# A change to a kernel

A Trainium2 kernel in raw Bass. Each change is traced through the code before it is run; then its result is given, and at the end why.

## The reference

~~~python
import numpy as np
import jax
import jax.numpy as jnp
def _softmax(x, axis=-1):
    return jax.nn.softmax(x, axis=axis)
def _gelu(x):
    return jax.nn.gelu(x, approximate=True)
def _silu(x):
    return jax.nn.silu(x)
def _sigmoid(x):
    return jax.nn.sigmoid(x)
def _layernorm(x, axis=-1, eps=1e-05):
    m = jnp.mean(x, axis=axis, keepdims=True)
    v = jnp.var(x, axis=axis, keepdims=True)
    return (x - m) / jnp.sqrt(v + eps)
def _scatter_add(tgt, idx, src, axis=0):
    return tgt.at[idx].add(src)
def _segment_sum(src, seg, n):
    return jax.ops.segment_sum(src, seg, n)
kernel_name = 'mk_rec_standalone_d1_rec_r8_b88c2e'
def setup_inputs(seed: int=0):
    np.random.seed(seed)
    _w = jnp.asarray
    def _rec_inputs():
        import jax
        import jax.numpy as jnp
        _rk = jax.random.key(seed)
        r_user = jax.random.randint(jax.random.fold_in(_rk, 1), (2048, 1), 16, 49993, jnp.int32)
        r_item = jnp.stack([jax.random.randint(jax.random.fold_in(jax.random.fold_in(_rk, 2), 0), (2048,), 1, 1000, jnp.int32), jax.random.randint(jax.random.fold_in(jax.random.fold_in(_rk, 2), 1), (2048,), 1, 1000, jnp.int32), jax.random.randint(jax.random.fold_in(jax.random.fold_in(_rk, 2), 2), (2048,), 0, 1000, jnp.int32)], axis=1)
        r_rec_his = jax.random.randint(jax.random.fold_in(_rk, 3), (2048, 200, 3), 0, 1000, jnp.int32)
        return (r_user, r_item, r_rec_his)
    r_user, r_item, r_rec_his = _rec_inputs()
    def _L0_rec_setup():
        import jax, jax.numpy as jnp
        import numpy as np
        B, L = (256, 200)
        D_FEAT = 32
        E = 3 * D_FEAT
        U = 64
        HID_ATT = 36
        H1, H2 = (200, 80)
        V_USER, V_ITEM = (6250, 1000)
        EPS = 1e-08
        def _dice(x, alpha, gamma, beta):
            mean = jnp.mean(x, axis=0, keepdims=True)
            var = jnp.var(x, axis=0, ddof=1, keepdims=True)
            xn = (x - mean) / jnp.sqrt(var + EPS) * gamma + beta
            p = jax.nn.sigmoid(xn)
            return alpha * (1.0 - p) * xn + p * xn
        key = jax.random.key(seed)
        ks = jax.random.split(key, 24)
        f = jax.random.normal
        inp = {'user': jax.random.randint(ks[0], (B, 1), 0, V_USER), 'item': jax.random.randint(ks[1], (B, 3), 0, V_ITEM), 'rec_his': jax.random.randint(ks[2], (B, L, 3), 0, V_ITEM), 'table_user': f(ks[3], (V_USER, U), dtype=jnp.float32) * 0.05, 'table_i1': f(ks[4], (V_ITEM, D_FEAT), dtype=jnp.float32) * 0.05, 'table_i2': f(ks[5], (V_ITEM, D_FEAT), dtype=jnp.float32) * 0.05, 'table_i3': f(ks[6], (V_ITEM, D_FEAT), dtype=jnp.float32) * 0.05, 'w_att1': f(ks[7], (HID_ATT, 4 * E), dtype=jnp.float32) * 0.05, 'b_att1': jnp.zeros((HID_ATT,), jnp.float32), 'w_att2': f(ks[8], (1, HID_ATT), dtype=jnp.float32) * 0.05, 'b_att2': jnp.zeros((1,), jnp.float32), 'w1': f(ks[9], (H1, 2 * E + U), dtype=jnp.float32) * 0.05, 'b1': jnp.zeros((H1,), jnp.float32), 'a1': f(ks[10], (H1,), dtype=jnp.float32) * 0.05, 'g1': jnp.ones((H1,), jnp.float32), 'be1': jnp.zeros((H1,), jnp.float32), 'w2': f(ks[11], (H2, H1), dtype=jnp.float32) * 0.05, 'b2': jnp.zeros((H2,), jnp.float32), 'a2': f(ks[12], (H2,), dtype=jnp.float32) * 0.05, 'g2': jnp.ones((H2,), jnp.float32), 'be2': jnp.zeros((H2,), jnp.float32), 'w3': f(ks[13], (1, H2), dtype=jnp.float32) * 0.05, 'b3': jnp.zeros((1,), jnp.float32)}
        return inp
    _L0_rec_all = _L0_rec_setup()
    _L0_rec_in = {k: v for k, v in _L0_rec_all.items() if k in ('table_user', 'table_i1', 'table_i2', 'table_i3', 'w_att1', 'b_att1', 'w_att2', 'b_att2', 'w1', 'b1', 'a1', 'g1', 'be1', 'w2', 'b2', 'a2', 'g2', 'be2', 'w3', 'b3')}
    del _L0_rec_all
    return {'r_user': r_user, 'r_item': r_item, 'r_rec_his': r_rec_his, 'L0_rec_table_user': _L0_rec_in['table_user'], 'L0_rec_table_i1': _L0_rec_in['table_i1'], 'L0_rec_table_i2': _L0_rec_in['table_i2'], 'L0_rec_table_i3': _L0_rec_in['table_i3'], 'L0_rec_w_att1': _L0_rec_in['w_att1'], 'L0_rec_b_att1': _L0_rec_in['b_att1'], 'L0_rec_w_att2': _L0_rec_in['w_att2'], 'L0_rec_b_att2': _L0_rec_in['b_att2'], 'L0_rec_w1': _L0_rec_in['w1'], 'L0_rec_b1': _L0_rec_in['b1'], 'L0_rec_a1': _L0_rec_in['a1'], 'L0_rec_g1': _L0_rec_in['g1'], 'L0_rec_be1': _L0_rec_in['be1'], 'L0_rec_w2': _L0_rec_in['w2'], 'L0_rec_b2': _L0_rec_in['b2'], 'L0_rec_a2': _L0_rec_in['a2'], 'L0_rec_g2': _L0_rec_in['g2'], 'L0_rec_be2': _L0_rec_in['be2'], 'L0_rec_w3': _L0_rec_in['w3'], 'L0_rec_b3': _L0_rec_in['b3']}
def reference(r_user, r_item, r_rec_his, L0_rec_table_user, L0_rec_table_i1, L0_rec_table_i2, L0_rec_table_i3, L0_rec_w_att1, L0_rec_b_att1, L0_rec_w_att2, L0_rec_b_att2, L0_rec_w1, L0_rec_b1, L0_rec_a1, L0_rec_g1, L0_rec_be1, L0_rec_w2, L0_rec_b2, L0_rec_a2, L0_rec_g2, L0_rec_be2, L0_rec_w3, L0_rec_b3):
    import jax
    import jax.numpy as jnp
    def _L0_rec_ref(user, item, rec_his, table_user, table_i1, table_i2, table_i3, w_att1, b_att1, w_att2, b_att2, w1, b1, a1, g1, be1, w2, b2, a2, g2, be2, w3, b3):
        import jax, jax.numpy as jnp
        import numpy as np
        B, L = (256, 200)
        D_FEAT = 32
        E = 3 * D_FEAT
        U = 64
        HID_ATT = 36
        H1, H2 = (200, 80)
        V_USER, V_ITEM = (6250, 1000)
        EPS = 1e-08
        def _dice(x, alpha, gamma, beta):
            mean = jnp.mean(x, axis=0, keepdims=True)
            var = jnp.var(x, axis=0, ddof=1, keepdims=True)
            xn = (x - mean) / jnp.sqrt(var + EPS) * gamma + beta
            p = jax.nn.sigmoid(xn)
            return alpha * (1.0 - p) * xn + p * xn
        user_emb = table_user[user[:, 0]]
        item_emb = jnp.concatenate([table_i1[item[:, 0]], table_i2[item[:, 1]], table_i3[item[:, 2]]], axis=1)
        ub = jnp.concatenate([table_i1[rec_his[:, :, 0]], table_i2[rec_his[:, :, 1]], table_i3[rec_his[:, :, 2]]], axis=2)
        mask = rec_his[:, :, 0] == 0
        q = jnp.broadcast_to(item_emb[:, None, :], ub.shape)
        att_in = jnp.concatenate([q, ub, q - ub, q * ub], axis=-1)
        h = att_in @ w_att1.T + b_att1
        score = (h @ w_att2.T + b_att2)[..., 0]
        score = jnp.where(mask, 0.0, score)
        browse = jnp.einsum('bl,ble->be', score, ub)
        feat = jnp.concatenate([item_emb, browse, user_emb], axis=-1)
        x = _dice(feat @ w1.T + b1, a1, g1, be1)
        x = _dice(x @ w2.T + b2, a2, g2, be2)
        x = jax.nn.sigmoid(x @ w3.T + b3)
        return x[:, 0]
    y = _L0_rec_ref(r_user, r_item, r_rec_his, L0_rec_table_user, L0_rec_table_i1, L0_rec_table_i2, L0_rec_table_i3, L0_rec_w_att1, L0_rec_b_att1, L0_rec_w_att2, L0_rec_b_att2, L0_rec_w1, L0_rec_b1, L0_rec_a1, L0_rec_g1, L0_rec_be1, L0_rec_w2, L0_rec_b2, L0_rec_a2, L0_rec_g2, L0_rec_be2, L0_rec_w3, L0_rec_b3)
    return y
_drawn_inputs = setup_inputs
def setup_inputs(seed=0):
    import zlib
    import numpy as np
    out = dict(_drawn_inputs(seed))
    spreads = {'L0_rec_b_att1': (0.0, 0.322),
     'L0_rec_b1': (0.0, 0.8),
     'L0_rec_g1': (1.0, 0.2),
     'L0_rec_be1': (0.0, 0.751),
     'L0_rec_b2': (0.0, 0.8),
     'L0_rec_g2': (1.0, 0.6),
     'L0_rec_be2': (0.0, 0.787)}
    factors = {'L0_rec_a1': 7.103, 'L0_rec_a2': 8.0}
    for name, (base, spread) in spreads.items():
        noise = np.random.default_rng([zlib.crc32(name.encode()), seed]).standard_normal(out[name].shape)
        drawn = base * np.exp(spread * noise) if base else spread * noise
        out[name] = jnp.asarray(drawn.astype(out[name].dtype))
    for name, factor in factors.items():
        out[name] = (out[name] * factor).astype(out[name].dtype)
    return out
~~~

## The kernel

This version passes the check below. Parts that the changes do not touch are left out, as marked.

~~~python
from contextlib import ExitStack
import concourse.bass as bass
from concourse import mybir
F32 = mybir.dt.float32
BF16 = mybir.dt.bfloat16
I32 = mybir.dt.int32
U32 = mybir.dt.uint32
ALU = mybir.AluOpType
ACT = mybir.ActivationFunctionType
AX = mybir.AxisListType
FEAT = (1, 2, 0)
def build(nc, r_user, r_item, r_his, table_user, table_i1, table_i2, table_i3, w_att1, b_att1,
          w_att2, b_att2, w1, b1, a1, g1, be1, w2, b2, a2, g2, be2, w3, b3, out):
    B, HIST, NF = r_his.shape
    V, D = table_i1.shape
    VU, DU = table_user.shape
    HID = w_att1.shape[0]
    H1, H2 = w1.shape[0], w2.shape[0]
    tables = (table_i1, table_i2, table_i3)
    E = NF * D
# ... lines 21 to 37 stand in the diff
        def pb(name, shape, dt=F32):
            return ctx.enter_context(nc.psum_tensor(name, shape, dt))
        def sem(name):
            return ctx.enter_context(nc.semaphore(name))
        scoretab = sb("scoretab", [128, 2, HALF // 4, 3, U, 4], BF16)
        scores_f = sb("scores_f", [HJ, HALF // 4, LO, 4])
        scores_b = sb("scores_b", [HJ, HALF // 4, 3, LO, 4], BF16)
# ... lines 45 to 59 stand in the diff
        digit_f = raw[:, :].bitcast(F32)
        digits_b = sb("digits_b", [HALF, 2, HIST * NF], BF16)
        iota_i = sb("iota_i", [POS, HI, 4], I32)
        iota_hi = sb("iota_hi", [POS, HI, 4], BF16)
        iota_lo = sb("iota_lo", [POS, LO, 4], BF16)
        identf = sb("identf", [128, 128])
        identb = sb("identb", [128, 128], BF16)
        table_blk = sb("table_blk", [HJ, LO, NF, D])
        tableT = sb("tableT", [E + 1, LO, HJ])
# ... lines 69 to 89 left out
        w1T = sb("w1T", [E, 3, 2, MH])
        w2_rows = weights_flat[0:H2, 1024:1024 + H1]
        w2T = sb("w2T", [MH, 2, H2])
# ... lines 93 to 107 left out
        sel = pb("sel", [128, 4, 512])
        hiT_ps = pb("hiT_ps", [128, 2, 1024], BF16)
        wsum_ps = pb("wsum_ps", [128, 512])
        misc = pb("misc", [128, 512])
        misc_b = misc[:, :].bitcast(BF16)
        weights_in = sem("weights_in")
        tables_in = sem("tables_in")
# ... lines 115 to 120 left out
        blk_zero = sem("blk_zero")
        const_ready = sem("const_ready")
# ... lines 123 to 127 left out
        raw_f_ready = sem("raw_f_ready")
        digit_step = sem("digit_step")
        digits_b_ready = sem("digits_b_ready")
        keep_ready = sem("keep_ready")
        hi_ready = sem("hi_ready")
        lo_ready = sem("lo_ready")
# ... lines 134 to 140 stand in the diff
        scaled_ready = sem("scaled_ready")
        wsum_full = sem("wsum_full")
        wsum_copied = sem("wsum_copied")
        scoretab_zero = sem("scoretab_zero")
        scores_split = sem("scores_split")
# ... lines 146 to 157 left out
        pool_passed = sem("pool_passed")
        pe_passed = sem("pe_passed")
# ... lines 160 to 179 stand in the diff
        FIRST = 7
        SC_LAG = 3
# ... lines 182 to 184 left out
        def _(sp):
            def await_ge(signal, value):
                sp.wait_ge(signal, value)
                if not isinstance(value, int):
                    sp.sem_inc(sp_passed, 1)
# ... lines 190 to 193 left out
            for j in range(NF):
                sp.dma_start(wa[:, :, j, :], wsrc[:, :, FEAT[j], :]).then_inc(weights_in, 16)
            sp.wait_ge(attw_ready, 1)
            sp.dma_start(w2col[0:HID, E:E + 1], w_att2.rearrange("o h -> h o")).then_inc(weights_in, 16)
            sp.dma_start(wd[0:HID, E:E + 1], b_att1.rearrange("(h o) -> h o", o=1)).then_inc(weights_in, 16)
            sp.dma_start(wd[HID:HID + 1, E:E + 1], b_att2.rearrange("(h o) -> h o", o=1)).then_inc(weights_in, 16)
# ... lines 200 to 221 stand in the diff
            def collect_sums(t, w):
                k = 4 * t + w
                await_ge(wsum_copied, 8 * k + 8)
                if not (isinstance(k, int) and k < 1):
                    await_ge(weightsum_in, NF * 16 * k)
# ... lines 227 to 233 stand in the diff
            def tile(t, last=False):
                load_rows(2 * t + 1)
                if not (isinstance(t, int) and t == 0):
# ... lines 237 to 255 left out
        def _(pool):
            n_step = [0]
            def await_ge(signal, value):
                pool.wait_ge(signal, value)
                if not isinstance(value, int):
                    pool.sem_inc(pool_passed, 1)
            def chain(ins):
                n_step[0] += 1
                ins.then_inc(pool_step, 1)
# ... lines 265 to 287 stand in the diff
                await_ge(ids_ready, 1 if isinstance(t, int) else 2 * t)
                for j in range(NF):
# ... lines 290 to 299 left out
            def split(t, n):
                k = t * STEPS + n
                hb, q0, p2 = n // 8, (n % 8) * 4, n % 2
                if n in (0, 8):
                    await_ge(keep_ready, (2 * t + hb + 1) * 2)
# ... lines 305 to 323 stand in the diff
                await_ge(scores_step, 2 * k + 1)
                pool.tensor_tensor(full, full, part[0], ALU.subtract).then_inc(scores_step, 1)
                await_ge(scores_step, 2 * k + 2)
# ... lines 327 to 335 stand in the diff
                    make_digits(2 * t + 1)
                if n == 3 and not last:
                    await_ge(misc_full, item_read(t))
                    gather_items(t + 1)
                if n == 4:
                    if not (isinstance(t, int) and t == 0):
                        await_ge(misc_full, misc_before(t, 4) + 1)
# ... lines 343 to 354 left out
            def item_read(t):
                return ITEM0 if isinstance(t, int) and t == 0 else misc_before(t - 1, 16) + 1
            chain(pool.memset(identf[:, :], 0.0))
# ... lines 358 to 367 stand in the diff
                src = item_ids[:, :, FEAT[c]] if c < NF else user_ids[:, :]
                if c == NF:
                    await_ge(user_ids_in, 16)
                chain(pool.tensor_copy(ids_raw[:, :], src))
                chain(pool.tensor_scalar(ids_neg[:, :], ids_raw[:, :], 0.0, float(rows), ALU.is_lt, ALU.mult))
                chain(pool.tensor_tensor(ids_f[:, :], ids_raw[:, :], ids_neg[:, :], ALU.add))
                chain(pool.tensor_scalar(ids_u[:, :, c], ids_f[:, :], 0.0, float(rows - 1), ALU.max, ALU.min))
            make_digits(0)
# ... lines 376 to 383 stand in the diff
                for n in range(2, STEPS + 2):
                    step(t + n // STEPS, n % STEPS)
            for n in range(2, STEPS):
                step(TILES - 1, n, last=True)
        @block.tensor
        def _(pe):
            def await_ge(signal, value):
                pe.wait_ge(signal, value)
                if not isinstance(value, int):
                    pe.sem_inc(pe_passed, 1)
            def hi_columns(s4, q, c):
                return onehot_hi[:, s4, q * HJ * 4 + c:q * HJ * 4 + c + 127 * 4 + 1:4]
# ... lines 396 to 401 stand in the diff
                    q = (s % 2) * 2 + c // 4
                    mm = pe.transpose(hiT_ps[:, s % 2, c * POS:(c + 1) * POS], hi_columns((s // 2) % 4, q, c % 4),
                                      identb[0:POS, 0:POS])
                mm.then_inc(hiT_full, 1)
            def read_scores(t, s):
                k = t * SLOTS + s
                pe.wait_ge(hiT_copied, k + 1)
# ... lines 409 to 421 stand in the diff
                n = s // 2
                pe.wait_ge(scaled_ready, t * STEPS + n + 1)
                if not (isinstance(k, int) and k < 1):
# ... lines 425 to 432 left out
            def task(what, seq, t):
# ... lines 434 to 436 left out
                if name == "attw":
                    await_ge(attw_ready, 3)
                    pe.matmul(misc[0:E, 0:1], wa[:, 0, :, :].rearrange("p j e -> p (j e)"), w2col[0:HID, E:E + 1],
                              start=True, stop=True)
                    pe.matmul(misc[0:E, 1:2], wa[:, 3, :, :].rearrange("p j e -> p (j e)"), w2col[0:HID, E:E + 1],
# ... lines 442 to 449 stand in the diff
                elif name == "w1T":
                    await_ge(small_in, 16 * N_SMALL)
# ... lines 452 to 473 left out
                elif name == "item":
                    await_ge(item_rows_in, (t + 1) * (NF * 16))
                    mm = pe.transpose(misc[0:E, 0:TILE], item_rows[:, :, :].rearrange("p j e -> p (j e)"),
                                      identf[:, :])
                elif name == "query":
                    if isinstance(t, int) and t == 0:
                        await_ge(mapq_ready, 1)
# ... lines 481 to 488 stand in the diff
                    for lo in range(LO):
                        mm = pe.matmul(misc[0:E, 0:TILE].rearrange("p (w b) -> p w b", w=4),
                                       table_blk[:, lo, :, :].rearrange("p j e -> p (j e)"),
                                       weightsum[0:HJ, :, lo, :], start=(lo == 0), stop=(lo == LO - 1))
                elif name == "userT":
                    await_ge(user_rows_in, (t + 1) * 16)
# ... lines 495 to 503 left out
            def slot(t, s, last=False):
# ... lines 505 to 518 left out
                if s >= SC_LAG:
                    add_scores(t, s - SC_LAG)
# ... lines 521 to 526 stand in the diff
            for s in range(FIRST):
                slot(0, s)
# ... lines 529 to 550 left out
        def _(act):
# ... lines 552 to 587 left out
            def task(what, seq, t):
                act.wait_ge(misc_full, seq + 1)
                name = what if isinstance(what, str) else what[0]
                if name == "attw":
                    act.activation(vcol[:, :], misc[0:E, 0:2], ACT.Copy).then_inc(vcol_ready, 1)
                    act.activation(mapq[0:E, E:E + 1], misc[0:E, 0:1], ACT.Copy)
# ... lines 594 to 601 stand in the diff
                    ins = act.activation(w1T[0:DU, 2, :, :].rearrange("p m h -> p (m h)"), misc[0:DU, 0:2 * MH], ACT.Copy)
                elif name == "w2T":
                    ins = act.activation(w2T[:, :, :].rearrange("p m h -> p (m h)"), misc[0:MH, 0:2 * H2], ACT.Copy)
                elif name == "digit":
                    kind, hb = what[1], what[2]
                    for j in range(NF):
                        ins = act.activation(
# ... lines 609 to 614 stand in the diff
                        act.wait_ge(item_kept, t)
                    ins = act.activation(item_now[0:E, :], misc[0:E, 0:TILE], ACT.Copy)
                elif name == "query":
                    ins = act.activation(queryT[:, :], misc[0:E + 1, 0:TILE], ACT.Copy)
                elif name == "scoretab":
# ... lines 620 to 629 stand in the diff
                    ins = act.activation(userT[:, :], misc[0:DU, 0:TILE], ACT.Copy)
                elif name == "layer1":
                    for m in range(2):
# ... lines 633 to 639 stand in the diff
                    copy_hiT(t + 1, 0)
                if s in in_slot:
                    what = in_slot[s]
# ... lines 643 to 651 left out
                elif not (isinstance(t, int) and t == 0):
                    copy_sums(t - 1, s - SC_LAG + SLOTS)
            act.wait_ge(blk_zero, 2)
# ... lines 655 to 660 stand in the diff
            with act.Fori(0, TILES - 1) as t:
                for s in range(FIRST, SLOTS + FIRST):
# ... lines 663 to 692 left out
            for q in range(4):
                act.wait_ge(head_full, 4 + q + 1)
                act.activation(probs[:, q * 512:(q + 1) * 512], sel[0:1, q, :], ACT.Sigmoid,
# ... lines 696 to 704 stand in the diff
                    elif n == 0:
# ... lines 706 to 766 stand in the diff
            dve.tensor_tensor(flat[0], flat[0], flat[2], ALU.add).then_inc(attw_ready, 1)
            dve.wait_ge(vcol_ready, 1)
            dve.wait_ge(const_ready, 1)
            dve.tensor_scalar(mapq[0:E, 0:E], identf[0:E, 0:E], vcol[:, 1:2], None, ALU.mult).then_inc(mapq_ready, 1)
            for hb in range(2):
# ... lines 772 to 779 stand in the diff
                for n in range(2, STEPS + 2):
                    step(t + n // STEPS, n % STEPS)
# ... lines 782 to 784 left out
            def chain(ins):
                tail_n[0] += 1
                ins.then_inc(dve_tail_pre, 1)
                dve.wait_ge(dve_tail_pre, tail_n[0])
# ... lines 789 to 839 left out
    rows = inputs["r_user"].shape[0]
# ... lines 841 to 844 left out
~~~

## The check

Each version is built for the chip and then run in the instruction-level simulator with its race detector on. The run must end, and the outputs must be finite and agree with the reference within bounds. A version can fail by a data race, a semaphore race, a deadlock, NaN or inf, wrong values, a read of memory that it has not written, or a refusal by the build. The simulator fills memory that was never written with NaN and refuses most reads of bytes that still belong to an earlier tile.

## Change 1, to the kernel above

~~~diff
--- before.py
+++ after.py
@@ -21,17 +21,19 @@
     EPS = 1e-8
     ROUND = 1.5 * 2.0 ** 23
     POS = HIST // 2
-    HI, LO = 42, 24
-    HJ, U = NF * HI, NF * LO
+    HI, LO = 40, 25
+    MID = LO // 2
+    FAR = 2.0 ** 100
+    HB = HI + 2
+    HJ, U = NF * HB, NF * LO
     TILE, HALF = 128, 64
     TILES = B // TILE
     STEPS = 16
     SLOTS = 32
     QUADS = HALF // 2
     MH = H1 // 2
-    assert HI * LO >= V and HJ <= 128 and STEPS * 8 == TILE and 2 * POS == HIST
-    FULL_HI = V // LO
-    REST = V - FULL_HI * LO
+    ROUNDS = ((0, 7), (7, 13), (13, 19), (19, 25))
+    assert HI * LO == V and HJ <= 126 and STEPS * 8 == TILE and 2 * POS == HIST
     with ExitStack() as ctx:
         def sb(name, shape, dt=F32):
             return ctx.enter_context(nc.sbuf_tensor(name, shape, dt))
@@ -45,15 +47,19 @@
         wsum_ring = sb("wsum_ring", [128, 2, U, TILE // 4])
         weightsum = sb("weightsum", [128, 4, LO, TILE // 4])
         onehot_hi = sb("onehot_hi", [POS, 4, 4 * HJ * 4 + 8], BF16)
-        onehot_lo = sb("onehot_lo", [POS, 4, 4, NF, LO, 4], BF16)
+        onehot_lo = sb("onehot_lo", [POS, 2, 4, NF, LO, 4], BF16)
         scaled_lo = sb("scaled_lo", [POS, 2, 4, 3, U, 4], BF16)
         hiT = sb("hiT", [128, 2, 8 * POS + 128 - POS], BF16)
-        picked = sb("picked", [POS, 2, 2, 4, U])
-        score = sb("score", [POS, 2, 4, 4])
+        score_j = sb("score_j", [POS, 2, 4, 4, NF])
+        score_2 = sb("score_2", [POS, 4, 4])
+        score = sb("score", [POS, 4, 4])
         score_m = sb("score_m", [POS, 4, 4])
         score_r = sb("score_r", [POS, 4, 4])
         parts = sb("parts", [POS, 2, 4, 3, 4], BF16)
         digits = sb("digits", [POS, 2, 2, QUADS, NF, 4], BF16)
+        lo_terms = sb("lo_terms", [POS, 2, QUADS, NF, 2, 4], BF16)
+        far_rows = sb("far_rows", [HI, 3, LO], BF16)
+        far = sb("far", [128, U], BF16)
         keep = sb("keep", [POS, 2, QUADS, 4])
         raw = sb("raw", [HALF, HIST * NF], I32)
         raw_f = sb("raw_f", [HALF, HIST * NF])
@@ -134,7 +140,11 @@
         hiT_full = sem("hiT_full")
         hiT_copied = sem("hiT_copied")
         sel_full = sem("sel_full")
-        picked_ready = sem("picked_ready")
+        lo_rows_ready = sem("lo_rows_ready")
+        lo_terms_ready = sem("lo_terms_ready")
+        far_made = sem("far_made")
+        far_in = sem("far_in")
+        far_zero = sem("far_zero")
         score_ready = sem("score_ready")
         split_step = sem("split_step")
         parts_ready = sem("parts_ready")
@@ -160,20 +170,22 @@
         sp_passed = sem("sp_passed")
         item_kept = sem("item_kept")
         out_done = sem("out_done")
-        prologue = (["attw"] + [("tableT", i) for i in range(6)] + ["w1T", "w1uT", "w2T"]
-                    + [("digit", 0, 0), ("digit", 1, 0), "item", "query"] + [("scoretab", r, 0) for r in range(3)])
+        def hi_rows(s4):
+            return onehot_hi[:, s4, 0:4 * HJ * 4].rearrange("p (g v c) -> p g v c", v=HB, c=4)
+        prologue = (["attw"] + [("tableT", i) for i in range(7)] + ["w1T", "w1uT", "w2T"]
+                    + [("digit", 0, 0), ("digit", 1, 0), "item", "query"] + [("scoretab", r, 0) for r in range(4)])
         DIGITS0 = prologue.index(("digit", 1, 0)) + 1
         ITEM0 = prologue.index("item") + 1
         FIN = ["userT", "finish", "layer1"]
-        in_slot = {0: ("scoretab", 0, 1), 1: ("scoretab", 1, 1), 2: ("scoretab", 2, 1),
+        in_slot = {0: ("scoretab", 0, 1), 1: ("scoretab", 1, 1), 2: ("scoretab", 2, 1), 3: ("scoretab", 3, 1),
                    4: "userT", 5: "finish", 6: "layer1", 7: ("digit", 0, 1), 8: ("digit", 1, 1),
-                   16: "item", 17: "query", 18: ("scoretab", 0, 0), 19: ("scoretab", 1, 0), 20: ("scoretab", 2, 0),
+                   16: "item", 17: "query", 18: ("scoretab", 0, 0), 19: ("scoretab", 1, 0), 20: ("scoretab", 2, 0), 21: ("scoretab", 3, 0),
                    23: ("digit", 0, 0), 24: ("digit", 1, 0)}
         order = sorted(in_slot)
         PER_TILE = len(order)
         def misc_before(t, slot):
             k = order.index(slot)
-            if isinstance(t, int) and t == 0 and slot < 3:
+            if isinstance(t, int) and t == 0 and slot < 4:
                 return len(prologue) + k
             return t * PER_TILE + (len(prologue) - len(FIN) + k)
         N_SMALL = 2 * NF + 1 + 3 + 8
@@ -200,22 +212,25 @@
             sp.wait_ge(blk_zero, 1)
             for j in range(NF):
                 src = tables[FEAT[j]]
-                sp.dma_start(table_blk[j * HI:j * HI + FULL_HI, :, j, :],
-                             src[0:FULL_HI * LO, :].rearrange("(h l) e -> h l e", l=LO)).then_inc(tables_in, 16)
-                sp.dma_start(table_blk[j * HI + FULL_HI:j * HI + FULL_HI + 1, 0:REST, j, :],
-                             src[FULL_HI * LO:V, :].rearrange("(h l) e -> h l e", l=REST)).then_inc(tables_in, 16)
+                sp.dma_start(table_blk[j * HB:j * HB + HI, :, j, :],
+                             src.rearrange("(h l) e -> h l e", l=LO)).then_inc(tables_in, 16)
+            sp.wait_ge(far_made, 3)
+            for j in range(NF):
+                c = slice(j * LO, (j + 1) * LO)
+                sp.dma_start(far[j * HB:j * HB + HI, c], far_rows[:, 0, :]).then_inc(far_in, 16)
+                sp.dma_start(far[j * HB + HI:(j + 1) * HB, c], far_rows[0:1, 1:3, :]).then_inc(far_in, 16)
             def load_rows(h):
                 await_ge(digits_b_ready, 2 * h)
                 sp.dma_start(raw[:, :], his_rows[bass.ds(h * HALF, HALF), :]).then_inc(raw_in, 16)
             def place_scores(t, hb):
                 g = 2 * t + hb
-                await_ge(scores_split, 3 * g + 3)
+                await_ge(scores_split, 4 * g + 4)
                 if isinstance(g, int) and g < 2:
                     sp.wait_ge(scoretab_zero, hb + 1)
                 else:
                     await_ge(sel_full, 16 * g - 16)
                 for j in range(NF):
-                    r = slice(j * HI, (j + 1) * HI)
+                    r = slice(j * HB, j * HB + HI)
                     sp.dma_start(scoretab[r, hb, :, :, j * LO:(j + 1) * LO, :].rearrange("p q k l b -> p (q k) (l b)"),
                                  scores_b[r, :, :, :, :].rearrange("p q k l b -> p (q k) (l b)")
                                  ).then_inc(scoretab_in, 16)
@@ -227,7 +242,7 @@
                 if w == 0 and not (isinstance(t, int) and t == 0):
                     await_ge(misc_full, misc_before(t, 5) + 1)
                 for j in range(NF):
-                    r = slice(j * HI, (j + 1) * HI)
+                    r = slice(j * HB, (j + 1) * HB)
                     sp.dma_start(weightsum[r, w, :, :].rearrange("p l b -> p (l b)"),
                                  wsum_ring[r, w % 2, j * LO:(j + 1) * LO, :].rearrange("p l b -> p (l b)")
                                  ).then_inc(weightsum_in, 16)
@@ -265,23 +280,24 @@
                 pool.wait_ge(pool_step, n_step[0])
             def make_digits(h):
                 await_ge(raw_in, (h + 1) * 16)
-                pool.tensor_copy(raw_f[:, :], raw[:, :]).then_inc(raw_f_ready, 1)
+                pool.tensor_scalar(raw_f[:, :], raw[:, :], -float(MID), None, ALU.add).then_inc(raw_f_ready, 1)
                 await_ge(raw_f_ready, h + 1)
-                pool.tensor_scalar(digit_f, raw_f[:, :], 1.0 / LO, -(LO - 1) / 2 / LO, ALU.mult, ALU.add
-                                   ).then_inc(digit_step, 1)
+                pool.tensor_scalar(digit_f, raw_f[:, :], 1.0 / LO, ROUND, ALU.mult, ALU.add).then_inc(digit_step, 1)
                 await_ge(digit_step, 2 * h + 1)
-                pool.tensor_scalar(digit_f, digit_f, ROUND, None, ALU.add).then_inc(digit_step, 1)
+                pool.tensor_scalar(digits_b[:, 1, :], digit_f, -ROUND, None, ALU.add).then_inc(digits_b_ready, 1)
+                await_ge(digits_b_ready, 2 * h + 1)
+                pool.tensor_scalar(digit_f, digit_f, -ROUND, float(LO), ALU.add, ALU.mult).then_inc(digit_step, 1)
                 await_ge(digit_step, 2 * h + 2)
-                pool.tensor_scalar(digits_b[:, 1, :], digit_f, -ROUND, float(LO), ALU.add, ALU.mult
-                                   ).then_inc(digits_b_ready, 1)
-                await_ge(digits_b_ready, 2 * h + 1)
-                pool.tensor_tensor(digits_b[:, 0, :], raw_f[:, :], digits_b[:, 1, :], ALU.subtract
-                                   ).then_inc(digits_b_ready, 1)
+                pool.tensor_tensor(digits_b[:, 0, :], raw_f[:, :], digit_f, ALU.subtract).then_inc(digits_b_ready, 1)
             def make_keep(n, hb):
                 d = [digits[:, hb, k, :, NF - 1, :] for k in range(2)]
+                lo = digits[:, hb, 0, :, :, :].rearrange("p q j c -> p (q j) c")
+                pool.tensor_tensor(lo_terms[:, hb, :, :, 1, :].rearrange("p q j c -> p (q j) c"), lo, lo, ALU.mult
+                                   ).then_inc(lo_terms_ready, 1)
                 pool.tensor_tensor(keep[:, hb, :, :], d[0], d[1], ALU.add).then_inc(keep_ready, 1)
                 await_ge(keep_ready, 2 * n + 1)
-                pool.tensor_scalar(keep[:, hb, :, :], keep[:, hb, :, :], 0.0, None, ALU.is_gt).then_inc(keep_ready, 1)
+                pool.tensor_scalar(keep[:, hb, :, :], keep[:, hb, :, :], -float(MID), None, ALU.is_gt
+                                   ).then_inc(keep_ready, 1)
             def gather_items(t):
                 pool.tensor_copy(ids_now[:, 0:NF], ids_u[:, bass.ds(t, 1), 0:NF].rearrange("p o f -> p (o f)")
                                  ).then_inc(ids_ready, 1)
@@ -305,19 +321,25 @@
                 pool.wait_ge(score_ready, 2 * k + 2)
                 if not (isinstance(k, int) and k < 2):
                     pool.wait_ge(scaled_ready, k - 1)
-                sc, kp = score[:, p2, :, :], keep[:, hb, q0:q0 + 4, :]
-                pool.tensor_tensor(score_m[:, :, :], sc, kp, ALU.mult)
-                pool.tensor_tensor(parts[:, p2, :, 0, :], sc, kp, ALU.mult).then_inc(split_step, 1)
-                pool.wait_ge(split_step, 2 * k + 1)
+                kp = keep[:, hb, q0:q0 + 4, :]
+                pool.tensor_tensor(score_2[:, :, :], score_j[:, p2, :, :, 0], score_j[:, p2, :, :, 1], ALU.add
+                                   ).then_inc(split_step, 1)
+                pool.wait_ge(split_step, 4 * k + 1)
+                pool.tensor_tensor(score[:, :, :], score_2[:, :, :], score_j[:, p2, :, :, 2], ALU.add
+                                   ).then_inc(split_step, 1)
+                pool.wait_ge(split_step, 4 * k + 2)
+                pool.tensor_tensor(score_m[:, :, :], score[:, :, :], kp, ALU.mult)
+                pool.tensor_tensor(parts[:, p2, :, 0, :], score[:, :, :], kp, ALU.mult).then_inc(split_step, 1)
+                pool.wait_ge(split_step, 4 * k + 3)
                 pool.tensor_tensor(score_r[:, :, :], score_m[:, :, :], parts[:, p2, :, 0, :], ALU.subtract)
                 pool.tensor_tensor(parts[:, p2, :, 1, :], score_m[:, :, :], parts[:, p2, :, 0, :], ALU.subtract
                                    ).then_inc(split_step, 1)
-                pool.wait_ge(split_step, 2 * k + 2)
+                pool.wait_ge(split_step, 4 * k + 4)
                 pool.tensor_tensor(parts[:, p2, :, 2, :], score_r[:, :, :], parts[:, p2, :, 1, :], ALU.subtract
                                    ).then_inc(parts_ready, 1)
             def split_scores(copied, g, r):
-                k = 3 * g + r
-                lo = slice(8 * r, 8 * r + 8)
+                k = 4 * g + r
+                lo = slice(*ROUNDS[r])
                 full, part = scores_f[:, :, lo, :], [scores_b[:, :, i, lo, :] for i in range(3)]
                 await_ge(misc_copied, copied)
                 pool.tensor_tensor(part[1], full, part[0], ALU.subtract).then_inc(scores_step, 1)
@@ -327,9 +349,9 @@
                 pool.tensor_tensor(part[2], full, part[1], ALU.subtract).then_inc(scores_split, 1)
             def step(t, n, last=False):
                 split(t, n)
-                if n in (1, 2, 3):
+                if n in (1, 2, 3, 4):
                     split_scores(misc_before(t, n - 1) + 1, 2 * t + 1, n - 1)
-                if n in (10, 11, 12) and not last:
+                if n in (10, 11, 12, 13) and not last:
                     split_scores(misc_before(t, n + 8) + 1, 2 * t + 2, n - 10)
                 if n == 0:
                     await_ge(misc_full, digit_read(t, 0))
@@ -358,10 +380,15 @@
             chain(pool.affine_select(out=identf[:, :], in_=identf[:, :], compare_op=ALU.not_equal, fill=1.0,
                                      base=0, pattern=[[-1, 128]], channel_multiplier=1))
             pool.tensor_copy(identb[:, :], identf[:, :]).then_inc(const_ready, 1)
-            chain(pool.iota(iota_i[:, :, :], pattern=[[LO, HI], [0, 4]], base=0, channel_multiplier=0))
+            chain(pool.iota(iota_i[:, :, :], pattern=[[1, HI], [0, 4]], base=0, channel_multiplier=0))
             chain(pool.tensor_copy(iota_hi[:, :, :], iota_i[:, :, :]))
-            chain(pool.iota(iota_i[:, 0:LO, :], pattern=[[1, LO], [0, 4]], base=0, channel_multiplier=0))
-            pool.tensor_copy(iota_lo[:, :, :], iota_i[:, 0:LO, :]).then_inc(const_ready, 1)
+            chain(pool.iota(iota_i[:, 0:LO, :], pattern=[[1, LO], [0, 4]], base=-MID, channel_multiplier=0))
+            chain(pool.tensor_copy(iota_lo[:, :, :], iota_i[:, 0:LO, :]))
+            column = iota_lo[0:HI, :, 0]
+            chain(pool.tensor_tensor(far_rows[:, 0, :], column, column, ALU.mult))
+            pool.tensor_scalar(far_rows[:, 0, :], far_rows[:, 0, :], -FAR, None, ALU.mult).then_inc(far_made, 1)
+            pool.tensor_scalar(far_rows[:, 1, :], column, 2.0 * FAR, None, ALU.mult).then_inc(far_made, 1)
+            pool.sem_inc(const_ready, 1)
             await_ge(item_ids_in, 16)
             for c in range(NF + 1):
                 rows = V if c < NF else VU
@@ -376,8 +403,8 @@
             gather_items(0)
             await_ge(misc_copied, DIGITS0)
             make_keep(0, 0)
-            for r in range(3):
-                split_scores(len(prologue) - 2 + r, 0, r)
+            for r in range(4):
+                split_scores(len(prologue) - 3 + r, 0, r)
             for n in range(2):
                 step(0, n)
             with pool.Fori(0, TILES - 1) as t:
@@ -396,6 +423,7 @@
             def transpose_hi(t, s):
                 k = t * SLOTS + s
                 pe.wait_ge(hi_ready, t * STEPS + s // 2 + 1)
+                pe.wait_ge(lo_rows_ready, t * STEPS + s // 2 + 1)
                 if not (isinstance(k, int) and k < 2):
                     pe.wait_ge(hiT_copied, k - 1)
                 for c in range(8):
@@ -409,13 +437,15 @@
                 if s in (0, 16):
                     pe.wait_ge(scoretab_in, (2 * t + s // 16 + 1) * (NF * 16))
                 if not (isinstance(k, int) and k < 2):
-                    pe.wait_ge(picked_ready, k - 1)
+                    pe.wait_ge(score_ready, k - 1)
                 for c in range(8):
                     b = (s % 16) * 4 + c // 2
+                    o = sel[:, 2 * (s % 2) + c // 4, (c % 4) * U:(c % 4 + 1) * U]
+                    rows = hiT[0:HJ, s % 2, c * POS:c * POS + 128]
+                    pe.matmul(o, rows, far[0:HJ, :], start=True, stop=False)
                     for i in range(3):
-                        mm = pe.matmul(sel[:, 2 * (s % 2) + c // 4, (c % 4) * U:(c % 4 + 1) * U],
-                                       hiT[0:HJ, s % 2, c * POS:c * POS + 128],
-                                       scoretab[0:HJ, s // 16, b // 4, i, :, b % 4], start=(i == 0), stop=(i == 2))
+                        mm = pe.matmul(o, rows, scoretab[0:HJ, s // 16, b // 4, i, :, b % 4],
+                                       start=False, stop=(i == 2))
                 mm.then_inc(sel_full, 1)
             def add_scores(t, s):
                 k = t * SLOTS + s
@@ -442,8 +472,8 @@
                               start=True, stop=True)
                     mm = pe.matmul(misc[0:E + 1, 2:E + 3], w2col[:, :], wd[:, :], start=True, stop=True)
                 elif name == "tableT":
-                    await_ge(tables_in, 2 * NF * 16)
-                    for i in range(4):
+                    await_ge(tables_in, NF * 16)
+                    for i in range(min(4, LO - 4 * what[1])):
                         lo = what[1] * 4 + i
                         mm = pe.transpose(misc[0:E, i * HJ:(i + 1) * HJ],
                                           table_blk[:, lo, :, :].rearrange("p j e -> p (j e)"), identf[0:HJ, 0:HJ])
@@ -481,8 +511,8 @@
                     mm = pe.matmul(misc[0:E + 1, 0:TILE], mapq[:, :], item_now[:, :], start=True, stop=True)
                 elif name == "scoretab":
                     r, hb = what[1], what[2]
-                    for i in range(8):
-                        mm = pe.matmul(misc[0:HJ, i * HALF:(i + 1) * HALF], tableT[:, 8 * r + i, :],
+                    for i, lo in enumerate(range(*ROUNDS[r])):
+                        mm = pe.matmul(misc[0:HJ, i * HALF:(i + 1) * HALF], tableT[:, lo, :],
                                        queryT[:, hb * HALF:(hb + 1) * HALF], start=True, stop=True)
                 elif name == "finish":
                     await_ge(weightsum_in, (t + 1) * (4 * NF * 16))
@@ -521,6 +551,7 @@
                 elif not (isinstance(t, int) and t == 0):
                     add_scores(t - 1, s - SC_LAG + SLOTS)
             pe.wait_ge(const_ready, 1)
+            pe.wait_ge(far_in, 2 * NF * 16)
             for seq, what in enumerate(prologue):
                 task(what, seq, 0)
             transpose_hi(0, 0)
@@ -594,8 +625,9 @@
                     ins = act.activation(mapq[E:E + 1, :], misc[E:E + 1, 2:E + 3], ACT.Copy)
                 elif name == "tableT":
                     i = what[1]
-                    ins = act.activation(tableT[0:E, 4 * i:4 * i + 4, :].rearrange("p l h -> p (l h)"),
-                                         misc[0:E, 0:4 * HJ], ACT.Copy)
+                    w = min(4, LO - 4 * i)
+                    ins = act.activation(tableT[0:E, 4 * i:4 * i + w, :].rearrange("p l h -> p (l h)"),
+                                         misc[0:E, 0:w * HJ], ACT.Copy)
                 elif name == "w1T":
                     ins = act.activation(w1T[:, 0:2, :, :].rearrange("p g m h -> p (g m h)"), misc[0:E, 0:4 * MH], ACT.Copy)
                 elif name == "w1uT":
@@ -609,6 +641,11 @@
                             digits[:, hb, kind, :, j, :].rearrange("p q (b c) -> p c q b", c=2),
                             misc_b[0:POS, 2 * j * HALF:(2 * j + 2) * HALF].rearrange("p (c q b) -> p c q b", c=2, b=2),
                             ACT.Copy)
+                        if kind == 0:
+                            ins = act.activation(
+                                lo_terms[:, hb, :, j, 0, :].rearrange("p q (b c) -> p c q b", c=2),
+                                misc_b[0:POS, 2 * j * HALF:(2 * j + 2) * HALF].rearrange("p (c q b) -> p c q b", c=2, b=2),
+                                ACT.Copy)
                 elif name == "item":
                     if not (isinstance(t, int) and t == 0):
                         act.activation(item_last[:, :], item_now[0:E, :], ACT.Copy).then_inc(item_kept, 1)
@@ -620,10 +657,10 @@
                     r, hb = what[1], what[2]
                     if r == 0 and not (isinstance(t, int) and t == 0 and hb == 0):
                         act.wait_ge(scoretab_in, (2 * t + hb) * (NF * 16))
-                    src = misc[0:HJ, :].rearrange("p (l q b) -> p l q b", l=8, b=4)
-                    act.activation(scores_f[:, :, 8 * r:8 * r + 8, :].rearrange("p q l b -> p l q b"), src, ACT.Copy)
-                    ins = act.activation(scores_b[:, :, 0, 8 * r:8 * r + 8, :].rearrange("p q l b -> p l q b"), src,
-                                         ACT.Copy)
+                    l0, l1 = ROUNDS[r]
+                    src = misc[0:HJ, 0:(l1 - l0) * HALF].rearrange("p (l q b) -> p l q b", l=l1 - l0, b=4)
+                    act.activation(scores_f[:, :, l0:l1, :].rearrange("p q l b -> p l q b"), src, ACT.Copy)
+                    ins = act.activation(scores_b[:, :, 0, l0:l1, :].rearrange("p q l b -> p l q b"), src, ACT.Copy)
                 elif name == "finish":
                     ins = act.activation(browseT[:, :], misc[0:E, 0:TILE], ACT.Copy)
                 elif name == "userT":
@@ -633,7 +670,21 @@
                         ins = act.activation(x1[:, m, bass.ds(t * TILE, TILE)], misc[0:MH, m * TILE:(m + 1) * TILE],
                                              ACT.Identity, bias=par1[:, 0, m:m + 1])
                 ins.then_inc(misc_copied, 1)
+            def lo_rows(t, n):
+                k = t * STEPS + n
+                hb, q0 = n // 8, (n % 8) * 4
+                if n in (0, 8):
+                    act.wait_ge(lo_terms_ready, 2 * t + hb + 1)
+                if not (isinstance(k, int) and k < 4):
+                    act.wait_ge(wsum_full, 2 * k - 6)
+                act.activation(hi_rows(n % 4)[:, :, HI:HB, :].rearrange("p g v c -> p g (v c)"),
+                               lo_terms[:, hb, q0:q0 + 4, :, :, :].rearrange("p q j s c -> p (q j) (s c)"), ACT.Copy
+                               ).then_inc(lo_rows_ready, 1)
             def slot(t, s, last=False):
+                if s % 2 and s < SLOTS - 3:
+                    lo_rows(t, s // 2 + 2)
+                elif s % 2 and not last:
+                    lo_rows(t + 1, s // 2 + 2 - STEPS)
                 if s < SLOTS - 1:
                     copy_hiT(t, s + 1)
                 elif not last:
@@ -655,6 +706,8 @@
             for seq, what in enumerate(prologue):
                 task(what, seq, 0)
             act.wait_ge(small_in, 16 * N_SMALL)
+            lo_rows(0, 0)
+            lo_rows(0, 1)
             copy_hiT(0, 0)
             for s in range(FIRST):
                 slot(0, s)
@@ -696,9 +749,9 @@
                                bias=b3s[:, :]).then_inc(head_copied, 1)
         @block.vector
         def _(dve):
-            def onehots(t, n):
+            def onehot(t, n, kind):
                 k = t * STEPS + n
-                hb, q0, s4 = n // 8, (n % 8) * 4, n % 4
+                hb, q0 = n // 8, (n % 8) * 4
                 if n in (0, 8):
                     if isinstance(t, int) and t == 0 and n == 0:
                         dve.wait_ge(misc_copied, DIGITS0)
@@ -706,61 +759,66 @@
                         dve.wait_ge(misc_copied, misc_before(t - 1, 24) + 1)
                     else:
                         dve.wait_ge(misc_copied, misc_before(t, 8) + 1)
-                if not (isinstance(k, int) and k < 4):
-                    dve.wait_ge(wsum_full, 2 * k - 6)
-                for kind, dst, iota, size, done in (
-                        (1, onehot_hi[:, s4, 0:4 * HJ * 4].rearrange("p (q v c) -> p q v c", v=HI, c=4), iota_hi, HI, hi_ready),
-                        (0, onehot_lo[:, s4, :, :, :, :].rearrange("p q j v c -> p (q j) v c"), iota_lo, LO, lo_ready)):
-                    src = digits[:, hb, kind, q0:q0 + 4, :, :].rearrange("p q j c -> p (q j) c")
-                    dve.tensor_tensor(dst,
-                                      src.unsqueeze(2).to_broadcast([POS, 4 * NF, size, 4]),
-                                      iota[:, :, :].unsqueeze(1).to_broadcast([POS, 4 * NF, size, 4]),
-                                      ALU.is_equal).then_inc(done, 1)
+                src = digits[:, hb, kind, q0:q0 + 4, :, :]
+                if kind == 1:
+                    if not (isinstance(k, int) and k < 4):
+                        dve.wait_ge(wsum_full, 2 * k - 6)
+                    dve.tensor_tensor(hi_rows(n % 4)[:, :, 0:HI, :],
+                                      src.rearrange("p q j c -> p (q j) c").unsqueeze(2)
+                                      .to_broadcast([POS, 4 * NF, HI, 4]),
+                                      iota_hi[:, :, :].unsqueeze(1).to_broadcast([POS, 4 * NF, HI, 4]),
+                                      ALU.is_equal).then_inc(hi_ready, 1)
+                else:
+                    if not (isinstance(k, int) and k < 2):
+                        dve.wait_ge(scaled_ready, k - 1)
+                    dve.tensor_tensor(onehot_lo[:, n % 2, :, :, :, :].rearrange("p q j v c -> p (q j) v c"),
+                                      src.rearrange("p q j c -> p (q j) c").unsqueeze(2)
+                                      .to_broadcast([POS, 4 * NF, LO, 4]),
+                                      iota_lo[:, :, :].unsqueeze(1).to_broadcast([POS, 4 * NF, LO, 4]),
+                                      ALU.is_equal).then_inc(lo_ready, 1)
             def pick(t, s):
                 k = t * SLOTS + s
                 n = s // 2
                 q0 = (s % 2) * 2
                 dve.wait_ge(sel_full, k + 1)
-                dve.wait_ge(lo_ready, t * STEPS + n + 1)
-                dve.tensor_tensor(picked[:, s % 2, :, :, :],
-                                  sel[0:POS, 2 * (s % 2):2 * (s % 2) + 2, 0:4 * U].rearrange("p q (c u) -> p q c u", c=4),
-                                  onehot_lo[:, n % 4, q0:q0 + 2, :, :, :].rearrange("p q j v c -> p q c (j v)"),
-                                  ALU.mult).then_inc(picked_ready, 1)
-                dve.wait_ge(picked_ready, k + 1)
-                dve.tensor_reduce(score[:, n % 2, q0:q0 + 2, :].rearrange("p q c -> p (q c)"),
-                                  picked[:, s % 2, :, :, :].rearrange("p q c u -> p (q c) u"), AX.X, ALU.add
-                                  ).then_inc(score_ready, 1)
+                dve.tensor_reduce(score_j[:, n % 2, q0:q0 + 2, :, :].rearrange("p q c j -> p q (c j)"),
+                                  sel[0:POS, 2 * (s % 2):2 * (s % 2) + 2, 0:4 * U].rearrange("p q (c v) -> p q c v", v=LO),
+                                  AX.X, ALU.max).then_inc(score_ready, 1)
             def scale(t, n):
                 k = t * STEPS + n
+                dve.wait_ge(lo_ready, k + 1)
                 dve.wait_ge(parts_ready, k + 1)
                 if not (isinstance(k, int) and k < 2):
                     dve.wait_ge(wsum_full, 2 * k - 2)
-                for q in range(4):
+                for i in range(3):
                     ins = dve.tensor_tensor(
-                        scaled_lo[:, n % 2, q, :, :, :],
-                        onehot_lo[:, n % 4, q, :, :, :].rearrange("p j v c -> p (j v) c").unsqueeze(1)
-                        .to_broadcast([POS, 3, U, 4]),
-                        parts[:, n % 2, q, :, :].unsqueeze(2).to_broadcast([POS, 3, U, 4]), ALU.mult)
+                        scaled_lo[:, n % 2, :, i, :, :],
+                        onehot_lo[:, n % 2, :, :, :, :].rearrange("p q j v c -> p q (j v) c"),
+                        parts[:, n % 2, :, i, :].unsqueeze(2).to_broadcast([POS, 4, U, 4]), ALU.mult)
                 ins.then_inc(scaled_ready, 1)
             def step(t, n, last=False):
                 pick(t, 2 * n)
                 pick(t, 2 * n + 1)
-                if n < STEPS - 2:
-                    onehots(t, n + 2)
-                elif not last:
-                    onehots(t + 1, n + 2 - STEPS)
+                for ahead, kind in ((2, 1), (1, 0)):
+                    if n < STEPS - ahead:
+                        onehot(t, n + ahead, kind)
+                    elif not last:
+                        onehot(t + 1, n + ahead - STEPS, kind)
                 scale(t, n)
             dve.memset(w2col[:, :], 0.0).then_inc(dve_tail_pre, 1)
             dve.memset(wd[:, :], 0.0).then_inc(dve_tail_pre, 1)
             dve.wait_ge(dve_tail_pre, 2)
             dve.memset(w2col[:, E:E + 1], 1.0).then_inc(attw_ready, 1)
             dve.memset(table_blk[:, :, :, :], 0.0).then_inc(blk_zero, 1)
+            dve.memset(far[:, :], 0.0).then_inc(far_zero, 1)
+            dve.wait_ge(far_zero, 1)
+            dve.memset(far_rows[:, 2, :], -FAR).then_inc(far_made, 1)
             dve.memset(hiT[:, :, 8 * POS:], 0.0).then_inc(dve_tail_pre, 1)
             dve.memset(onehot_hi[:, :, 4 * HJ * 4:], 0.0).then_inc(dve_tail_pre, 1)
             dve.memset(tableT[E:E + 1, :, :], 0.0).then_inc(dve_tail_pre, 1)
             dve.memset(item_now[E:E + 1, :], 1.0)
             dve.wait_ge(dve_tail_pre, 5)
-            dve.memset(tableT[E:E + 1, :, (NF - 1) * HI:NF * HI], 1.0).then_inc(blk_zero, 1)
+            dve.memset(tableT[E:E + 1, :, (NF - 1) * HB:NF * HB], 1.0).then_inc(blk_zero, 1)
             dve.wait_ge(weights_in, (NF + 3) * 16)
             flat = [wa[:, a, :, :].rearrange("p j e -> p (j e)") for a in range(4)]
             dve.tensor_tensor(wd[0:HID, 0:E], flat[1], flat[2], ALU.subtract).then_inc(attw_ready, 1)
@@ -772,8 +830,9 @@
                 dve.memset(scoretab[:, hb, :, :, :, :].rearrange("p q k u b -> p (q k u b)").bitcast(F32), 0.0
                            ).then_inc(scoretab_zero, 1)
             dve.wait_ge(const_ready, 2)
-            onehots(0, 0)
-            onehots(0, 1)
+            onehot(0, 0, 1)
+            onehot(0, 1, 1)
+            onehot(0, 0, 0)
             for n in range(2):
                 step(0, n)
             with dve.Fori(0, TILES - 1) as t:
~~~

### Trace

1. Hunks in order.
- Constants: HI 42→40, LO 24→25, MID=12, FAR=2^100, HB=42, HJ=126, U=75, ROUNDS.
- Buffers: `onehot_lo` 4→2 slots. `picked` goes. `score_j`, `score_2`, `lo_terms`, `far_rows`, `far` arrive.
- Semaphores: `picked_ready` goes. `lo_rows_ready`, `lo_terms_ready`, `far_made`, `far_in`, `far_zero` arrive.
- Schedule: seven `tableT` tasks and four `scoretab` rounds.
- SP: whole-table DMAs, six `far` DMAs, strides HB, `scores_split` 4 per half.
- Pool: centred digits, squares in `make_keep`, score sum over features, 4 `split_step` per step, four rounds, `far_rows`, `const_ready` by `sem_inc`.
- PE: waits on `lo_rows_ready` and `far_in`, a `far` matmul before the three score matmuls, slot freed by `score_ready`.
- ACT: partial `tableT` copy, `lo_terms`, `lo_rows`, rounds.
- DVE: split `onehot`, `pick` as a max, `scale` over parts, extra memsets.

2. Digits. raw-12 lies in -12..987; divided by 25 it is -0.48..39.48, which ROUND rounds to 0..39 with lo in -12..12. Is an id ever halfway? No, 0.48 < 0.5. `iota_hi` counts 0..39 and `iota_lo` starts at -12. Only raw 0 gives hi+lo = -12, so `is_gt` -12 masks that id alone. `digit_f` is rewritten in place after `await_ge(digits_b_ready, 2 * h + 1)`. Its last reader gives 2h+2, which `load_rows` awaits before refilling `raw`.

3. The far trick. The active hi row gives -FAR·lo², row 40 gives d·2FAR·lo, row 41 gives d²·(-FAR): together -FAR(lo-d)². Are operands exact in bf16? Squares reach 144, integers up to 256 fit, and FAR is a power of two. At lo=d the sum is exactly 0, so three score parts add onto 0. Elsewhere it is at most -2^100 and at least -576·2^100, below fp32 overflow. `far` is block diagonal, so the max over each feature's 25 columns is that feature's score, and the Pool adds three. `scoretab` rows 40 and 41 stay zero, since `place_scores` writes `j * HB` to `j * HB + HI` only.

4. Accumulation flags. `start=True` clears the bank's bits over the written quadrants, per the Trainium skill's PSUM page. Chunk c+1's far matmul clears after chunk c's group is closed, so no open sum is lost. Columns: 4·75=300 ≤ 512. Misc: 4·126=504, 7·64=448. All fit one bank.

5. Extra rows in the weighted sum. Do rows 40 and 41, now d and d², spoil `finish`? `weightsum` copies them finite, and `table_blk` there is zero from the memset behind `blk_zero`, so they contribute 0. The last `hi_columns` slice ends at 3·504+3+509 = 2024, the width of `onehot_hi`; the pad stays zeroed.

6. Making `far`. DVE: `far` memset, `wait_ge(far_zero, 1)`, then a `far_made` increment. Pool adds two after chained inputs. SP waits 3, the total, so every writer is done. PE waits `far_in` 96 = 6·16. The second DMA has destination [2,25] and source [1,2,25]: 50 elements each, partition in dim 0 on both sides. Whether the builder wants equal rank is not shown; nothing printed refuses it.

7. `const_ready`. `sem_inc` is a sequencer instruction; can it fire early? The `iota_lo` copy and the following product are chained with waits on `pool_step`, issued after the `identb` copy. All cores finish earlier shares before later ones, so the value 1 comes first from `identb`. DVE's wait for 2 follows both iotas.

8. `lo_rows`. Slots s=1,3,..27 give n=2..15; 29 and 31 give the next tile's 0 and 1; the prologue gives 0 and 1. Reuse of `onehot_hi[n%4]` waits `wsum_full` 2k-6, the count after slot 2(k-4)+1. Can ACT at slot 2n-3 deadlock? The needed add of slot 2n-7 occurs in PE slot 2n-4, which needs `copy_hiT` 2n-4 (ACT slot 2n-5) and sums copy 2n-8 (ACT slot 2n-5). Both are earlier. For k=4 it is PE slot 4 before ACT slot 5. It closes.

9. `lo_terms`. ACT writes term 0, Pool term 1, ACT reads both behind `lo_terms_ready`. The prologue `make_keep(0, 0)` follows `misc_copied` DIGITS0, which also covers ACT's own write. Overwrite: `lo_rows(t,7)` is at ACT slot 11, the next digit task at 23; for the other half, slot 27 against slot 7 of the next tile. PE has waited on `lo_rows_ready` past those rows by its slots 23 and 7, before it raises the `misc_full` that ACT's digit task waits on. The calls of `make_keep` in the loop are left out. ACT slot 13 needs one from Pool step ≤ 6 and slot 29 one from step ≤ 14; the digit tasks are at slots 8 and 24, which leaves room.

10. DVE. Step m issues hi(m+2) and lo(m+1). The lo buffer (m+1)%2 was read by scale(m-1), and the wait is `scaled_ready` m, already reached. `scale(m)` waits `lo_ready` m+1; step m-1 or the initial `onehot(0, 0, 0)` gave it. Is `digits` overwritten at ACT slot 23 before lo(7) is read? Lo(7) is in DVE step 6, and PE slot 23 has waited on `hi_ready` of later steps. Closed. Operand shapes are [100,4,75,4], with three free dims.

11. `score_j` slot n%2: pick n+2 follows scale(n), which waited `parts_ready` n+1, after the Pool's reads. The PE's `score_ready` k-1 means pick k-2 has finished, freeing the two banks. `split_step` is raised four times per step (score_2, score, part 0, part 1), matching waits 4k+1..4k+4. `score_2` and `score` are rewritten only after their reads were waited on.

12. Rounds. The prologue ends with four scoretab tasks; the first leaves `misc_copied` at len-3, matching `len(prologue) - 3 + r`. Steps 1..4 map to slots 0..3 and steps 10..13 to 18..21. `misc_before` at t=0 treats slots below 4 as before FIN, which is right. `scores_split` 4g+4 matches. The reuse of `scores_f` waits on `scoretab_in` of the previous half.

13. Space, bytes per partition. Growth: scoretab 2304, scores 640, wsum_ring 768, weightsum 512, scaled_lo 576, lo_terms 3072, far pair 300, score buffers about 450, tables 888. Savings: onehot_lo 4416, picked 4608. Net is about 0.5 KiB; the total cannot be formed.

14. Weighing. No printed line yields a fault. The riskiest new access is ACT's write of rows 40 and 41 into `onehot_hi` beside DVE's write. The bytes are disjoint; `wait_ge(lo_rows_ready, ...)` orders the transposes and `wsum_full` 2k-6 orders the reuse. Residual risks are the rank of the small DMA and the unprinted place of `make_keep`. The forecast is that the run should end with matching values.

Verdict before the run: it passes the check (chance of passing: 77 in 100).

### Result

The version passed the check.

## Why change 1 passed

A near version gave wrong values:

~~~text
output 0 (2048,): relative error 3.980e-02 (under 2e-2 is asked for); farthest at (1067,): 0.7705094814300537 for 0.6697753667831421
~~~

From that version to this one:

~~~diff
--- before.py
+++ after.py
@@ -819,5 +819,5 @@
             dve.memset(item_now[E:E + 1, :], 1.0)
             dve.wait_ge(dve_tail_pre, 5)
-            dve.memset(tableT[E:E + 1, :, (NF - 1) * HI:NF * HI], 1.0).then_inc(blk_zero, 1)
+            dve.memset(tableT[E:E + 1, :, (NF - 1) * HB:NF * HB], 1.0).then_inc(blk_zero, 1)
             dve.wait_ge(weights_in, (NF + 3) * 16)
             flat = [wa[:, a, :, :].rearrange("p j e -> p (j e)") for a in range(4)]
~~~

Feature blocks in the 126 columns now start every `HB` = 42 columns, so feature slot 2 occupies 84 to 125. Row `E` of `tableT` meets the last row of `queryT`, which carries the per-query constant of the attention score. The constant must be added once per history item, so row `E` may be 1 only in the last block. The line `dve.memset(tableT[E:E + 1, :, (NF - 1) * HB:NF * HB], 1.0)` sets exactly columns 84 to 125. Its two extra columns, 124 and 125, are harmless: `place_scores` copies only `slice(j * HB, j * HB + HI)`.

The near version kept `HI`, which sets columns 80 to 119. Columns 80 and 81 are hi digits 38 and 39 of slot 1, so ids 950 to 999 there add the constant again. Columns 120 to 123 are hi digits 36 to 39 of slot 2, so ids 900 to 999 there lose it. Every value stays finite and every wait is met, which fits the message: relative error 3.980e-02 against 2e-2, with 0.7705 for 0.6698 at (1067,). The deciding rule is in the code: every block index into the 126 columns needs the stride that built them.

On a chip. No chip run of this version is shown, and a pass in the simulator leaves that open.

The trace in hindsight. The forecast was right. Steps 3 and 4 carried it: the far sum is zero only at the matching digit, and each bank group closes before the next clear. The riskiest line was never traced: no step follows row `E` of `tableT`, and step 1's DVE entry names extra memsets but not this memset's changed stride. Step 13 is slightly off: "score buffers about 450" is 384 net, since `score_j` adds 384, `score_2` adds 64 and `score` gives back 64. The net growth stays under 0.5 KiB. The result settles the doubt about the rank of the small DMA for the build and simulator. It also settles the loop calls of `make_keep`, which steps 9 and 14 left to unprinted lines. Step 8 also leaned on left-out slot bodies for the sums copy.

To carry over. When a change splits one constant into a block stride and a used width, check every slice over the packed axis, one-time memsets of bias or constant rows included, and work out which columns each sets.
